# A change to a kernel

A Trainium2 kernel in raw Bass. Each change is traced through the code before it is run; then its result is given, and at the end why.

## The inputs

The reference program's inputs, by name, type and shape:

~~~text
x: float32 [64, 128, 512]
adj: float32 [64, 128, 128]
L0_gnn_n2e_q_w: float32 [512, 512]
L0_gnn_n2e_q_b: float32 [512]
L0_gnn_n2e_k_w: float32 [512, 512]
L0_gnn_n2e_k_b: float32 [512]
L0_gnn_n2e_v_w: float32 [512, 512]
L0_gnn_n2e_v_b: float32 [512]
L0_gnn_e2n_q_w: float32 [512, 512]
L0_gnn_e2n_q_b: float32 [512]
L0_gnn_e2n_k_w: float32 [512, 512]
L0_gnn_e2n_k_b: float32 [512]
L0_gnn_e2n_v_w: float32 [512, 512]
L0_gnn_e2n_v_b: float32 [512]
L0_gnn_norm1_g: float32 [512]
L0_gnn_norm1_b: float32 [512]
L0_gnn_norm2_g: float32 [512]
L0_gnn_norm2_b: float32 [512]
L0_gnn_norm3_g: float32 [512]
L0_gnn_norm3_b: float32 [512]
L0_gnn_ffn_w1: float32 [2048, 512]
L0_gnn_ffn_b1: float32 [2048]
L0_gnn_ffn_w2: float32 [512, 2048]
L0_gnn_ffn_b2: float32 [512]
~~~

## The kernel

This version passes the check below. Parts that the changes do not touch are left out, as marked.

~~~python
from contextlib import ExitStack
import concourse.bass as bass
from concourse import mybir
P = 128
D = 512
C = D // P
B = 64
T = B * P
GB = 4
GT = GB * P
NG = B // GB
H = 8
HD = D // H
FF = 4 * D
FC = FF // P
# ... lines 16 to 21 left out
F16 = mybir.dt.float16
# ... lines 23 to 36 left out
NORM_TILES = {"dve_scratch": [P, 2 + GB], "moments": [P, GB, 2], "spread": [P, GB], "rstd": [P, GB]}
def wait(engine, semaphore, value):
    if isinstance(value, int) and value <= 0:
        return
    engine.wait_ge(semaphore, value)
# ... lines 42 to 61 left out
class Shared:
    def __init__(self, nc, ctx):
        def sb(n, shape, dtype=F32):
            return ctx.enter_context(nc.sbuf_tensor(n, shape, dtype))
        def sem(n):
            return ctx.enter_context(nc.semaphore(n))
        self.weight_hi = {w: sb(f"weight_{w}_hi", [P, C, D], F32R) for w in "vkq"}
        self.weight_lo = {w: sb(f"weight_{w}_lo", [P, C, D], F32R) for w in "vkq"}
        self.source_raw = sb("source_raw", [P, C, GT])
        self.source_hi = [sb(f"source_hi{p}", [P, C, GT], F32R) for p in range(2)]
        self.source_lo = [sb(f"source_lo{p}", [P, C, GT], F32R) for p in range(2)]
        self.bias_row = sb("bias_row", [P, D])
# ... lines 74 to 84 stand in the diff
        self.feed_forward = {n: sb(f"ffn_{n}", shape) for n, shape in {"bias_1": [P, FC], "stats": [P, GB, 6], **NORM_TILES}.items()}
        self.proj_bank, self.score_bank = (
            [ctx.enter_context(nc.psum_tensor(f"{n}{i}", [P, 512], F32)) for i in range(count)]
# ... lines 88 to 94 stand in the diff
            def sb(n, shape, dtype=F32R):
                return reused.enter_context(nc.sbuf_tensor(n, shape, dtype))
            def block_of(n):
                return sb(f"{n}_hi", [P, C, D]), sb(f"{n}_lo", [P, C, D])
# ... lines 99 to 109 left out
        self.pieces = []
# ... lines 111 to 122 left out
    def load(self, sp, n):
        wait(sp, self.ready, n - 1)
        half = self.raw[:, 2 * (n % 2):2 * (n % 2) + 2, :]
        sp.dma_start(half, self.pieces[n][0]).then_inc(self.arrived[n % 2], 16)
    def high(self, act, n):
        act.wait_ge(self.arrived[n % 2], 16 * (n // 2 + 1))
        half = self.raw[:, 2 * (n % 2):2 * (n % 2) + 2, :]
        self.nc.scalar.copy(self.pieces[n][1], half).then_inc(self.hi_ready, 1)
    def low(self, dve, n):
        _, hi, lo = self.pieces[n]
# ... lines 133 to 139 stand in the diff
    def ends(group):
        return isinstance(group, int) and group == last_group
    def opens(group):
        return isinstance(group, int) and group % NG == 0 and group < last_group
    def below(group, count):
        return isinstance(group, int) and group < count
    def at(group, value):
        return isinstance(group, int) and group == value
# ... lines 148 to 151 left out
    def sb(n, shape, dtype, where):
        return where.enter_context(nc.sbuf_tensor(f"att_{n}", shape, dtype))
    def sem(n):
        return ctx.enter_context(nc.semaphore(f"att_{n}"))
    def bank(n):
        return ctx.enter_context(nc.psum_tensor(f"att_{n}", [P, 512], F32))
# ... lines 158 to 166 stand in the diff
    stats = small["stats"]
    dve_scratch, moments, spread, rstd = (small[n] for n in NORM_TILES)
    with ExitStack() as early:
        weight_raw = {w: sb(f"weight_{w}_raw", [P, C, D], F32, early) for w in "vkq"}
    with ExitStack() as reused:
# ... lines 172 to 180 left out
        adj = sb("adj", [P, GB, P], F32, reused)
        mask = sb("mask", [P, GB, P], F32, reused)
        probs = sb("probs", [P, UNIT, P], F32, reused)
        p_hi = sb("p_hi", [P, UNIT, P], F16, reused)
        p_lo = sb("p_lo", [P, UNIT, P], F16, reused)
        pt_hi = sb("pt_hi", [P, UNIT, P], F16, reused)
# ... lines 187 to 192 stand in the diff
    tokens_in = [sem(f"tokens_in{u}") for u in range(C)]
    source_in, bias_v_in = m.source_in, m.bias_row_in
    weight_hi, weight_lo = sem("weight_hi"), sem("weight_lo")
    first_source_in, first_weight_in = ([sem(f"first_{w}_in{c}") for c in range(C)] for w in ("source", "weight"))
    zeroed, sp_steps = sem("zeroed"), sem("sp_steps")
    source_hi_ready, source_ready = m.source_hi_ready, m.source_ready
    query_hi_ready, query_ready = sem("query_hi_ready"), sem("query_ready")
    key_half_ready = sem("key_half_ready")
    projected, proj_hi_ready, proj_split = sem("projected"), sem("proj_hi_ready"), sem("proj_split")
    v_middle_ready, values_ready = sem("v_middle_ready"), sem("values_ready")
    mask_ready = sem("mask_ready")
    scored, masked, exped = sem("scored"), sem("masked"), sem("exped")
    p_hi_ready, p_lo_ready, hi_turned, lo_turned = sem("p_hi_ready"), sem("p_lo_ready"), sem("hi_turned"), sem("lo_turned")
    weighed, inverted = sem("weighed"), sem("inverted")
# ... lines 207 to 213 stand in the diff
    query_view = passes[1]["query_source"].rearrange("(c p) t -> p c t", p=P)
    residual_view = residual.rearrange("(b p) d -> p b d", p=P)
    out_view = [p["out_features"].rearrange("(c p) t -> p c t", p=P) for p in passes]
    out_tokens_view = passes[1]["out_tokens"].rearrange("(b p) d -> p b d", p=P)
# ... lines 218 to 223 left out
    def pass_of(group, own):
        return group // NG if isinstance(group, int) else own
    def pair(data, u):
        return data[:, :, u * P:(u + 1) * P]
    def weight_in(sp, n, w):
        sp.dma_start(weight_raw[w][:], passes[n]["w" + w].rearrange("(c p) n -> p c n", p=P)).then_inc(weights_in[w], 16)
    def value_bias_in(sp, n):
        sp.dma_start(bias_v[:], row(passes[n]["bv"])).then_inc(bias_v_in, 16)
    def load_source(sp, g, own):
# ... lines 233 to 240 stand in the diff
        n = pass_of(g, own)
        sp.dma_start(pair(tokens, u), residual_view[:, bass.ds((g - n * NG) * GB, GB), u * P:(u + 1) * P]).then_inc(tokens_in[u], 16)
    def turn_probabilities(sp, n):
        wait(sp, weighed, n)
        sp.sem_inc(sp_steps, 1)
        sp.wait_ge(p_hi_ready, 2 * n + 2)
        sp.sem_inc(sp_steps, 1)
        sp.dma_start_transpose(pt_hi[:], p_hi[:].rearrange("p j i -> p (j i)")).then_inc(hi_turned, 16)
# ... lines 249 to 258 stand in the diff
        sp.dma_start(out_tokens_view[:, bass.ds((g - NG) * GB, GB), :], total[parity][:]).then_inc(tokens_out, 16)
    @block.sync
    def _(sp):
        value_weights = passes[0]["wv"].rearrange("(c p) n -> p c n", p=P)
        for c in range(C):
            sp.dma_start(source_raw[:, c, :], source_view[0][:, c, 0:GT]).then_inc(first_source_in[c], 16)
# ... lines 265 to 271 stand in the diff
            sp.dma_start(tile, data).then_inc(constants_in, 16)
        sp.dma_start(adj[:], passes[0]["adjacency"][:, 0:GB, :]).then_inc(adj_in, 16)
        load_source(sp, 1, 0)
        value_bias_in(sp, 0)
# ... lines 276 to 284 stand in the diff
                following = g + 1 - after * NG
                sp.wait_ge(mask_ready, g + 1)
                sp.dma_start(adj[:], passes[after]["adjacency"][:, bass.ds(following * GB, GB), :]).then_inc(adj_in, 16)
# ... lines 288 to 291 left out
            if own == 1 and after == 1:
                sp.wait_ge(query_ready, C * (g + 1 - NG))
                sp.dma_start(query_raw[:], query_view[:, :, bass.ds((g + 1 - NG) * GT, GT)]).then_inc(query_in, 16)
            if after == 2:
                sp.wait_ge(query_ready, C * NG)
                for n in range(2):
# ... lines 298 to 312 stand in the diff
                sp.wait_ge(biased, C * NG)
# ... lines 314 to 338 stand in the diff
            act.wait_ge(first_source_in[c], 16)
            nc.scalar.copy(source_hi[0][:, c, :], source_raw[:, c, :]).then_inc(source_hi_ready, 1)
            act.wait_ge(first_weight_in[c], 16)
            nc.scalar.copy(wh["v"][:, c, :], weight_raw["v"][:, c, :]).then_inc(weight_hi, 1)
        def weights_high(n, w):
            act.wait_ge(weights_in[w], 16 * n + (0 if w == "v" else 16))
            for c in range(C):
# ... lines 346 to 352 stand in the diff
            act.wait_ge(projected, n + 1)
            nc.scalar.copy(v_part[parity][0][:, b, :], value_bank(g, b)[:]).then_inc(proj_hi_ready, 1)
        def key_high(g, own, u):
            act.wait_ge(projected, key_place(g, u) + 1)
            nc.scalar.activation(k_hi[0:HD, 0, :], key_bank(u)[0:HD, :], ACT.Identity,
                                 bias=bias_k[own][0:HD, u:u + 1]).then_inc(key_half_ready, 1)
            nc.scalar.activation(k_hi[HD:P, 1, :], key_bank(u)[HD:P, :], ACT.Identity,
                                 bias=bias_k[own][HD:P, u:u + 1]).then_inc(proj_hi_ready, 1)
# ... lines 361 to 387 left out
        def body(g, parity, before, own, after):
            if ends(g):
                n = C * g - 1
                for h in range(2):
                    exponentials(n, 1, h)
# ... lines 393 to 398 stand in the diff
                first = starts(g) and u == 0
                if u == 2 and own != after:
                    act.wait_ge(projected, value_place(g, 3) + 1)
                    if after == 1:
# ... lines 403 to 414 left out
                key_high(g, own, u)
                query_high(g, own, u)
# ... lines 417 to 433 stand in the diff
                    value_high(g + 1, 1 - parity, u - 2)
            if own != after and after == 1:
# ... lines 436 to 438 left out
        over_passes(body)
    def inverse_spread(pool, g):
# ... lines 441 to 447 stand in the diff
        nc.gpsimd.memset(pool_scratch[:], 0.0).then_inc(zeroed, 1)
        pool.wait_ge(zeroed, 6)
        def value_low(g, parity, b):
# ... lines 451 to 453 left out
            nc.gpsimd.tensor_tensor(v_part[parity][2][:, b, :], v_rest[:, b % 2, :], v_part[parity][1][:, b, :],
                                    ALU.subtract).then_inc(values_ready, 1)
# ... lines 456 to 460 left out
        def split_source(g, parity, chunks):
            for c in chunks:
                pool.wait_ge(source_hi_ready, C * g + C + c + 1)
                nc.gpsimd.tensor_tensor(source_lo[1 - parity][:, c, :], source_raw[:, c, :],
                                        source_hi[1 - parity][:, c, :].bitcast(F32), ALU.subtract).then_inc(source_ready, 1)
        def add_bias(g, u):
            pool.wait_ge(tokens_in[u], 16 * g + 16)
            nc.gpsimd.tensor_tensor(pair(tokens, u), pair(tokens, u),
                                    bias_v[:, u * P:(u + 1) * P].rearrange("p (o d) -> p o d", o=1).to_broadcast([P, GB, P]),
                                    ALU.add).then_inc(biased, 1)
        value_low(0, 0, 0)
        pool.wait_ge(bias_v_in, 16)
# ... lines 473 to 481 stand in the diff
            add_bias(g, 2)
            if not starts(g):
                inverse_spread(pool, g - 1)
            value_low(g, parity, 3)
# ... lines 486 to 502 stand in the diff
        nc.vector.reciprocal(row_inverse[:, u % 2, :], row_sum[:, u % 2, :]).then_inc(inverted, 1)
        dve.wait_ge(inverted, n + 1)
# ... lines 505 to 512 stand in the diff
            b, column = j // 2, u * P + (j % 2) * HD
            here = slice(column, column + HD)
            last = nc.vector.scalar_tensor_tensor(total[parity][:, b, here], out_bank[:, j * HD:(j + 1) * HD],
                                                  row_inverse[:, u % 2, j:j + 1], tokens[:, b, here], ALU.mult, ALU.add)
        last.then_inc(summed, 1)
# ... lines 518 to 525 left out
    def _(dve):
# ... lines 527 to 530 left out
        def weights_low(n, w, chunks=range(C)):
            for c in chunks:
                dve.wait_ge(weight_hi, C * (3 * n + "vkq".index(w)) + c + 1)
                nc.vector.tensor_tensor(wl[w][:, c, :], weight_raw[w][:, c, :], wh[w][:, c, :].bitcast(F32),
                                        ALU.subtract).then_inc(weight_lo, 1)
        for c in range(C):
            dve.wait_ge(source_hi_ready, c + 1)
            nc.vector.tensor_tensor(source_lo[0][:, c, :], source_raw[:, c, :], source_hi[0][:, c, :].bitcast(F32),
                                    ALU.subtract).then_inc(source_ready, 1)
# ... lines 540 to 546 stand in the diff
            wait(dve, values_ready, GB * g + b - 1)
            nc.vector.tensor_tensor(v_rest[:, b % 2, :], value_bank(g, b)[:], v_part[parity][0][:, b, :],
                                    ALU.subtract).then_inc(proj_split, 1)
# ... lines 550 to 577 left out
        def first_queries():
            for c in range(C):
                dve.wait_ge(query_hi_ready, c + 1)
                nc.vector.tensor_tensor(query_lo[:, c, :], query_raw[:, c, :], query_hi[:, c, :].bitcast(F32),
                                        ALU.subtract).then_inc(query_ready, 1)
        def body(g, parity, before, own, after):
            if ends(g):
                n = C * g - 1
                mask_and_maximum(n, None)
                for h in range(2):
# ... lines 588 to 593 stand in the diff
                first = starts(g) and u == 0
                if first:
# ... lines 596 to 599 left out
                if u == 0:
                    dve.wait_ge(adj_in, 16 * g + 16)
                    wait(dve, masked, UNIT * C * g)
                    nc.vector.tensor_scalar(mask[:], adj[:], 0.0, MASKED, ALU.is_le, ALU.mult).then_inc(mask_ready, 1)
                    if not first:
                        value_rest(g, parity, 1)
                elif u < C - 1:
# ... lines 607 to 614 stand in the diff
                key_low(g, own, u)
                query_low(g, own, u)
                if u == 2 and own != after:
                    if after == 1:
                        weights_low(1, "v")
                    else:
                        feed_forward.low(dve, 0)
                        feed_forward.low(dve, 1)
                if u < 2:
                    if not starts(g):
# ... lines 625 to 641 stand in the diff
            pe.wait_ge(values_ready, GB * g + GB)
        wait(pe, summed, n)
        pe.wait_ge(hi_turned, 16 * (n + 1))
        pe.wait_ge(lo_turned, 16 * (n + 1))
        for j in range(UNIT):
# ... lines 647 to 651 left out
            for i, (p, value) in enumerate(products):
                last = nc.tensor.matmul(out, p, value, start=(i == 0), stop=(i == len(products) - 1))
        last.then_inc(weighed, 1)
    @block.tensor
    def _(pe):
        def parts(a, b):
            return ((a[0], b[0]), (a[0], b[1]), (a[1], b[0]))
        def project(place, bank, products, chunks=range(C)):
            if chunks[0] == 0:
                wait(pe, proj_split, place - PROJ_BANKS + 1)
            for c in chunks:
                for i, (stationary, moving) in enumerate(products(c)):
# ... lines 664 to 670 stand in the diff
            for c in range(C):
                if opens(g) and b == 0:
                    if starts(g):
                        pe.wait_ge(source_ready, c + 1)
# ... lines 675 to 682 stand in the diff
            x = [s[parity] for s in (source_hi, source_lo)]
            project(key_place(g, u) + skipped(g, u), key_bank(u), lambda c: parts([w[:, c, u * P:(u + 1) * P] for w in (wh["k"], wl["k"])],
                                                                  [s[:, c, :] for s in x]))
        def queries(g, parity, own, u):
            if u == 0:
                if own == 1:
                    pe.wait_ge(query_ready, C * (g - NG) + C)
# ... lines 690 to 693 left out
                                                                      [s[:, c, :] for s in x]))
# ... lines 695 to 701 stand in the diff
                b = 2 * h + i
                products = parts([q[:, b * P:(b + 1) * P] for q in (q_hi, q_lo)],
                                 [k[:, :, b * P:(b + 1) * P] for k in (k_hi, k_lo)])
                for n, (q, k) in enumerate(products):
                    last = nc.tensor.matmul(
# ... lines 707 to 711 left out
        def body(g, parity, before, own, after):
            if ends(g):
                return
            for u in range(C):
                keys(g, parity, own, u)
# ... lines 717 to 757 stand in the diff
def feed_forward_pass(nc, ctx, m, block, weights, attention, source, nodes, x, b2, node_gain, node_shift, gain, shift, out):
    def starts(group):
        return isinstance(group, int) and group == 0
    def ends(group):
        return isinstance(group, int) and group == NG
    def whole(group):
        return not (isinstance(group, int) and group >= NG - 1)
    def sem(n):
# ... lines 766 to 772 stand in the diff
    bias_1 = m.feed_forward["bias_1"]
    pool_scratch = m.pool_scratch
    dve_scratch, moments, spread, rstd = (m.feed_forward[n] for n in NORM_TILES)
    stats = m.feed_forward["stats"]
    up_bank = m.proj_bank[0:2]
    down_bank = m.score_bank + m.proj_bank[2:4]
    tokens_in = sem("tokens_in")
    source_in, source_hi_ready, source_ready = m.source_in, m.source_hi_ready, m.source_ready
    x_in, x_shifted = sem("x_in"), sem("x_shifted")
    before = 2 * NG
# ... lines 783 to 785 left out
    spread_ready, rstd_ready, centred = sem("spread_ready"), sem("rstd_ready"), sem("centred")
    gained, topped = sem("gained"), sem("topped")
    node_rows_in, bias_joined, scaled = sem("node_rows_in"), sem("bias_joined"), sem("scaled")
    stored, last_stored = sem("stored"), sem("last_stored")
    source_view = source.rearrange("(c p) t -> p c t", p=P)
    nodes_view = nodes.rearrange("(b p) d -> p b d", p=P)
    x_view = x.rearrange("(b p) d -> p b d", p=P)
    out_view = out.rearrange("(b p) d -> p b d", p=P)
    AHEAD = 4
# ... lines 795 to 824 stand in the diff
                load_source(g + 1)
            if not starts(g):
                wait(sp, topped, GB * (g - 1))
                sp.dma_start(x_tile[:], x_view[:, bass.ds((g - 1) * GB, GB), :]).then_inc(x_in, 16)
                if ends(g):
                    for b in range(GB):
                        sp.wait_ge(centred, GB * (g - 1) + b + 1)
# ... lines 832 to 843 left out
    def _(act):
# ... lines 845 to 848 left out
        def body(g, parity):
            for c in range(FC):
                act.wait_ge(raised, FC * g + c + 1)
                wait(act, hidden_ready, FC * g + c - 1)
                nc.scalar.activation(hidden[:, c % 2, :], up_bank[c % 2][:], ACT.Gelu,
                                     bias=bias_1[:, c:c + 1]).then_inc(activated, 1)
# ... lines 855 to 872 stand in the diff
        def finish():
            g = NG - 1
            pool.wait_ge(x_in, 16 * NG)
            for b in range(GB):
                nc.gpsimd.tensor_tensor(x_tile[:, b, :], x_tile[:, b, :], shift_row[:], ALU.add).then_inc(x_shifted, 1)
# ... lines 878 to 913 left out
    def _(dve):
# ... lines 915 to 961 left out
        def body(g, parity):
            for c in range(FC):
                if not ends(g):
                    dve.wait_ge(hidden_hi_ready, FC * g + c + 1)
                    nc.vector.tensor_tensor(hidden_lo[:, c % 2, :], hidden[:, c % 2, :], hidden_hi[:, c % 2, :].bitcast(F32),
                                            ALU.subtract).then_inc(hidden_ready, 1)
                if starts(g):
                    if AHEAD + c < len(weights.pieces):
# ... lines 970 to 977 stand in the diff
                        dve.wait_ge(lowered, GB * (g - 1) + b + 1)
                        dve.wait_ge(biased, GB * (g - 1) + b + 1)
                        nc.vector.tensor_tensor(tokens[:, b, :], down_bank[b][:], tokens[:, b, :], ALU.add).then_inc(summed, 1)
# ... lines 981 to 1006 left out
    def _(pe):
        for semaphore, value in attention["banks_free"]:
# ... lines 1009 to 1011 left out
        def up(g, parity, c):
# ... lines 1013 to 1020 left out
            for i, (w, s) in enumerate(products):
                last = nc.tensor.matmul(up_bank[c % 2][:], w, s, start=(i == 0), stop=(i == len(products) - 1))
            last.then_inc(raised, 1)
        def down(g, c):
# ... lines 1025 to 1029 left out
            for b in range(GB):
                products = parts([h[:, c % 2, b * P:(b + 1) * P] for h in (hidden_hi, hidden_lo)],
                                 [w[:, c % 4, :] for w in weights.w2[c // 4]])
                for i, (h, w) in enumerate(products):
                    last = nc.tensor.matmul(down_bank[b][:], h, w, start=(c == 0 and i == 0), stop=(c == FC - 1 and i == 2))
                if c == FC - 1:
                    last.then_inc(lowered, 1)
        def body(g, parity):
# ... lines 1038 to 1045 stand in the diff
                    attention["weigh_last"](pe, 2 + WEIGH.index(c))
                if c == 0 and not starts(g):
# ... lines 1048 to 1054 stand in the diff
        block = ctx.enter_context(nc.Block())
# ... lines 1056 to 1062 stand in the diff
    import numpy as np
    import concourse.bacc as bacc
# ... lines 1065 to 1071 left out
    x = np.ascontiguousarray(inputs["x"]).reshape(T, D)
    adj = np.asarray(inputs["adj"])
    arrays = {
        "x": x,
# ... lines 1076 to 1082 stand in the diff
            arrays[f"{side}_{p}_w"] = weights_t(f"{side}_{p}_w")
        for p in "qk":
            arrays[f"{side}_{p}_b"] = columns(f"{side}_{p}_b")
        arrays[f"{side}_v_b"] = vector(f"{side}_v_b")
# ... lines 1087 to 1096 left out
    scratch = {"edges_t": nc.dram_tensor("edges_t", (D, T), F32).ap(),
               "nodes_t": nc.dram_tensor("nodes_t", (D, T), F32).ap(),
               "nodes": nc.dram_tensor("nodes", (T, D), F32).ap()}
# ... lines 1100 to 1106 stand in the diff
    return result.results[0]["out"].reshape(B, P, D)
~~~

## The check

Each version is built for the chip and then run in the instruction-level simulator with its race detector on. The run must end, and the outputs must be finite and agree with the reference within bounds. A version can fail by a data race, a semaphore race, a deadlock, NaN or inf, wrong values, a read of memory that it has not written, or a refusal by the build. The simulator fills memory that was never written with NaN and refuses most reads of bytes that still belong to an earlier tile.

## Change 1, to the kernel above

~~~diff
--- before.py
+++ after.py
@@ -74,11 +74,11 @@
         self.gain_row = sb("gain_row", [P, D])
         self.shift_row = sb("shift_row", [P, D])
         self.normed = sb("normed", [P, GB, D])
-        self.turned = sb("turned", [P, 2, C, P])
+        self.turned = sb("turned", [P, C, 2, P])
         self.half = sb("minus_half", [P, GB])
         self.pool_scratch = sb("pool_scratch", [P, 4])
         self.attention = {n: sb(f"att_{n}", shape) for n, shape in {
-            "identity": [P, P], "bias_q0": [P, C], "bias_q1": [P, C], "bias_k0": [P, C], "bias_k1": [P, C],
+            "shift_by_mean": [P, GB], "bias_q0": [P, C], "bias_q1": [P, C], "bias_k0": [P, C], "bias_k1": [P, C],
             "gain0": [P, C], "gain1": [P, C], "shift0": [P, C], "shift1": [P, C],
             "minus_max": [P, UNIT], "row_sum": [P, 2, UNIT], "row_inverse": [P, 2, UNIT], "stats": [P, GB, C, 6],
             **NORM_TILES}.items()}
@@ -88,7 +88,7 @@
             for n, count in (("proj", PROJ_BANKS), ("score", 2)))
         self.source_in, self.source_hi_ready, self.source_ready = sem("source_in"), sem("source_hi_ready"), sem("source_ready")
         self.bias_row_in, self.norm_in = sem("bias_row_in"), sem("norm_in")
-        self.turned_out = [sem("turned_out0"), sem("turned_out1")]
+        self.turned_out = sem("turned_out")
 class FeedForwardWeights:
     def __init__(self, nc, ctx, m, w1, w2, b1):
         with ExitStack() as reused:
@@ -133,7 +133,7 @@
         dve.wait_ge(self.hi_ready, n + 1)
         half = self.raw[:, 2 * (n % 2):2 * (n % 2) + 2, :]
         self.nc.vector.tensor_tensor(lo, half, hi.bitcast(F32), ALU.subtract).then_inc(self.ready, 1)
-def attention_passes(nc, ctx, m, block, passes, feed_forward, nodes_features, residual, identity_in):
+def attention_passes(nc, ctx, m, block, passes, feed_forward, nodes_features, residual):
     last_group = 2 * NG
     def starts(group):
         return isinstance(group, int) and group == 0
@@ -158,9 +158,9 @@
     wh, wl, source_raw, source_hi, source_lo = m.weight_hi, m.weight_lo, m.source_raw, m.source_hi, m.source_lo
     bias_v, turned, half = m.bias_row, m.turned, m.half
     proj_bank, score_bank = m.proj_bank, m.score_bank
-    out_bank, turn_bank = bank("out"), bank("turn")
+    out_bank = bank("out")
     small = m.attention
-    identity, minus_max, row_sum, row_inverse = (small[n] for n in ("identity", "minus_max", "row_sum", "row_inverse"))
+    shift_by_mean, minus_max, row_sum, row_inverse = (small[n] for n in ("shift_by_mean", "minus_max", "row_sum", "row_inverse"))
     bias_q, bias_k, gain_column, shift_column = (
         [small[f"{w}{n}"] for n in range(2)] for w in ("bias_q", "bias_k", "gain", "shift"))
     pool_scratch = m.pool_scratch
@@ -187,6 +187,9 @@
         pt_lo = sb("pt_lo", [P, UNIT, P], F16, reused)
         tokens = sb("tokens", [P, GB, D], F32, reused)
         even_sum = sb("even_sum", [P, GB, D], F32, reused)
+        token_hi = sb("token_hi", [P, 2, D], F16, reused)
+        token_lo = sb("token_lo", [P, 2, D], F16, reused)
+    turned_hi, turned_lo = (data[:].bitcast(F16).rearrange("p (b c t) -> p b c t", b=2, c=C) for data in (m.gain_row, m.shift_row))
     total = [even_sum, m.normed]
     weights_in = {w: sem(f"weight_{w}_in") for w in "vkq"}
     constants_in, query_in, adj_in = sem("constants_in"), sem("query_in"), sem("adj_in")
@@ -207,7 +210,9 @@
     biased, summed, stats_ready, moments_ready = sem("biased"), sem("summed"), sem("stats_ready"), sem("moments_ready")
     spread_ready, rstd_ready = sem("spread_ready"), sem("rstd_ready")
     centred = sem("centred")
-    turned_ready, turned_copied = sem("turned_ready"), sem("turned_copied")
+    token_hi_ready, token_lo_ready = sem("token_hi_ready"), sem("token_lo_ready")
+    token_hi_turned, token_lo_turned = sem("token_hi_turned"), sem("token_lo_turned")
+    mean_scaled, turned_high, turned_whole = sem("mean_scaled"), sem("turned_high"), sem("turned_whole")
     turned_out = m.turned_out
     tokens_out = sem("tokens_out")
     source_view = [f.rearrange("(c p) t -> p c t", p=P) for f in (passes[0]["source"], passes[1]["source"], nodes_features)]
@@ -233,8 +238,7 @@
         sp.wait_ge(source_ready, C * g)
         n = pass_of(g, own)
         if n >= 1:
-            for s in turned_out:
-                sp.wait_ge(s, 32 * (g - NG + 1))
+            sp.wait_ge(turned_out, 32 * (g - NG + 1))
         sp.dma_start(source_raw[:], source_view[n][:, :, bass.ds((g - n * NG) * GT, GT)]).then_inc(source_in, 16)
     def load_tokens(sp, g, own, u):
         wait(sp, summed, C * (g - 1) + u + 1)
@@ -249,10 +253,23 @@
         sp.wait_ge(p_lo_ready, 2 * n + 2)
         sp.sem_inc(sp_steps, 1)
         sp.dma_start_transpose(pt_lo[:], p_lo[:].rearrange("p j i -> p (j i)")).then_inc(lo_turned, 16)
-    def store_turned(sp, g, own, b):
-        sp.wait_ge(turned_copied, GB * g + b + 1)
+    def turn_tokens(sp, g, q):
+        n = 2 * g + q
+        wait(sp, turned_whole, n)
+        sp.sem_inc(sp_steps, 1)
+        sp.wait_ge(token_hi_ready, n + 1)
+        sp.sem_inc(sp_steps, 1)
+        sp.dma_start_transpose(turned_hi.rearrange("p b c t -> p (b c) t"),
+                               token_hi[:].rearrange("p b d -> p (b d)")).then_inc(token_hi_turned, 16)
+        sp.wait_ge(token_lo_ready, n + 1)
+        sp.sem_inc(sp_steps, 1)
+        sp.dma_start_transpose(turned_lo.rearrange("p b c t -> p (b c) t"),
+                               token_lo[:].rearrange("p b d -> p (b d)")).then_inc(token_lo_turned, 16)
+    def store_turned(sp, g, own, q):
+        sp.wait_ge(turned_whole, 2 * g + q + 1)
         n = pass_of(g, own)
-        sp.dma_start(out_view[n][:, :, bass.ds((g - n * NG) * GT + b * P, P)], turned[:, b % 2]).then_inc(turned_out[b % 2], 16)
+        sp.dma_start(out_view[n][:, :, bass.ds((g - n * NG) * GT + q * 2 * P, 2 * P)],
+                     turned[:].rearrange("p c b t -> p c (b t)")).then_inc(turned_out, 16)
     def store_tokens(sp, g, parity):
         sp.wait_ge(centred, GB * g + GB)
         sp.sem_inc(sp_steps, 1)
@@ -265,7 +282,7 @@
             sp.dma_start(weight_raw["v"][:, c, :], value_weights[:, c, :]).then_inc(first_weight_in[c], 16)
         weight_in(sp, 0, "k")
         weight_in(sp, 0, "q")
-        for tile, data in ((identity[:], identity_in), (bias_q[0][:], passes[0]["bq"]), (bias_k[0][:], passes[0]["bk"]),
+        for tile, data in ((bias_q[0][:], passes[0]["bq"]), (bias_k[0][:], passes[0]["bk"]),
                            (bias_q[1][:], passes[1]["bq"]), (bias_k[1][:], passes[1]["bk"]),
                            (gain_column[0][:], passes[0]["gain"]), (shift_column[0][:], passes[0]["shift"]),
                            (gain_column[1][:], passes[1]["gain"]), (shift_column[1][:], passes[1]["shift"])):
@@ -276,9 +293,11 @@
         load_tokens(sp, 0, 0, 0)
         def body(g, parity, before, own, after):
             if ends(g):
-                store_turned(sp, g - 2, 1, GB - 1)
                 feed_forward.load_bias(sp)
                 turn_probabilities(sp, C * g - 1)
+                store_turned(sp, g - 2, 1, 0)
+                turn_tokens(sp, g - 2, 1)
+                store_turned(sp, g - 2, 1, 1)
                 return
             load_tokens(sp, g, own, 1)
             if not at(g, last_group - 1):
@@ -298,15 +317,14 @@
                     feed_forward.load(sp, n)
             if not starts(g):
                 turn_probabilities(sp, C * g - 1)
-            if not below(g, 2):
-                store_turned(sp, g - 2, own, 3)
             load_tokens(sp, g, own, 2)
             turn_probabilities(sp, C * g)
+            if not below(g, 2):
+                store_turned(sp, g - 2, (g - 2) // NG, 0)
+                turn_tokens(sp, g - 2, 1)
             load_tokens(sp, g, own, 3)
             load_source(sp, g + 2, own)
             turn_probabilities(sp, C * g + 1)
-            if not starts(g):
-                store_turned(sp, g - 1, before, 0)
             if own != after and after == 1:
                 sp.wait_ge(weight_lo, 4 * C)
                 sp.dma_start(query_raw[:], query_view[:, :, 0:GT]).then_inc(query_in, 16)
@@ -314,25 +332,30 @@
                 value_bias_in(sp, 1)
             if not at(g, last_group - 1):
                 load_tokens(sp, g + 1, after, 0)
+            turn_probabilities(sp, C * g + 2)
+            if not below(g, 2):
+                store_turned(sp, g - 2, (g - 2) // NG, 1)
             if not starts(g):
-                store_turned(sp, g - 1, before, 1)
-            turn_probabilities(sp, C * g + 2)
-            if not starts(g):
-                store_turned(sp, g - 1, before, 2)
+                turn_tokens(sp, g - 1, 0)
                 if before == 1:
                     store_tokens(sp, g - 1, 1 - parity)
             if after == 2:
                 for n in range(2, 4):
                     feed_forward.load(sp, n)
         over_passes(body)
-    def copy_turned(act, g, own, b):
-        own = pass_of(g, own)
-        act.wait_ge(turned_ready, GB * g + b + 1)
-        wait(act, turned_out[b % 2], 16 * (2 * g + b // 2))
+    def centre(act, g, parity, graphs):
+        act.wait_ge(mean_scaled, 2 * g + 2)
+        for b in graphs:
+            data = total[parity][:, b, :]
+            nc.scalar.activation(data, data, ACT.Identity, bias=shift_by_mean[:, b:b + 1], scale=rstd[:, b:b + 1]).then_inc(centred, 1)
+    def scale_turned(act, g, q):
+        n = 2 * g + q
+        own = g // NG
+        act.wait_ge(token_hi_turned, 16 * (n + 1))
+        wait(act, turned_out, 16 * n)
         for c in range(C):
-            last = nc.scalar.activation(turned[:, b % 2, c, :], turn_bank[:, c * P:(c + 1) * P], ACT.Identity,
-                                        bias=shift_column[own][:, c:c + 1], scale=gain_column[own][:, c:c + 1])
-        last.then_inc(turned_copied, 1)
+            nc.scalar.activation(turned[:, c, :, :], turned_hi[:, :, c, :], ACT.Identity, bias=shift_column[own][:, c:c + 1],
+                                 scale=gain_column[own][:, c:c + 1]).then_inc(turned_high, 1)
     @block.scalar
     def _(act):
         for c in range(C):
@@ -346,7 +369,7 @@
                 nc.scalar.copy(wh[w][:, c, :], weight_raw[w][:, c, :]).then_inc(weight_hi, 1)
         for w in "kq":
             weights_high(0, w)
-        act.wait_ge(constants_in, 9 * 16)
+        act.wait_ge(constants_in, 8 * 16)
         act.wait_ge(zeroed, 6)
         def value_high(g, parity, b):
             n = value_place(g, b)
@@ -393,6 +416,8 @@
                     probabilities_high(n, h)
                 feed_forward.high(act, 2)
                 feed_forward.high(act, 3)
+                scale_turned(act, g - 2, 0)
+                scale_turned(act, g - 2, 1)
                 return
             for u in range(C):
                 n = C * g + u - 1
@@ -417,17 +442,16 @@
                 if u < 2:
                     split_source(g, parity, range(2 * u, 2 * u + 2))
                 if u == 0 and not below(g, 2):
-                    copy_turned(act, g - 2, own, 3)
+                    scale_turned(act, g - 2, 0)
+                if u == 2 and not below(g, 2):
+                    scale_turned(act, g - 2, 1)
                 if u == 2 and not starts(g):
-                    copy_turned(act, g - 1, before, 0)
-                    copy_turned(act, g - 1, before, 1)
+                    centre(act, g - 1, 1 - parity, range(0, 2))
                 if u == 3:
+                    if not starts(g):
+                        centre(act, g - 1, 1 - parity, range(2, 4))
                     if own == 1 and after == 1:
                         split_queries(g + 1)
-                    if not starts(g):
-                        copy_turned(act, g - 1, before, 2)
-                    if at(g, last_group - 1):
-                        copy_turned(act, g - 1, before, 3)
                 if u < 2:
                     value_high(g, parity, u + 2)
                 elif not at(g, last_group - 1):
@@ -441,7 +465,22 @@
         pool_gate(pool, moments_ready, GB * g + GB, pool_scratch)
         nc.gpsimd.tensor_scalar(spread[:], moments[:, :, 1], EPS, None, ALU.add).then_inc(spread_ready, 1)
         pool.wait_ge(spread_ready, g + 1)
+        if not starts(g):
+            pool.wait_ge(centred, GB * g)
         nc.gpsimd.tensor_tensor(rstd[:], spread[:], half[:], ALU.pow).then_inc(rstd_ready, 1)
+        nc.gpsimd.tensor_scalar(shift_by_mean[:], moments[:, :, 0], -1.0, None, ALU.mult).then_inc(mean_scaled, 1)
+        pool.wait_ge(rstd_ready, g + 1)
+        pool.wait_ge(mean_scaled, 2 * g + 1)
+        nc.gpsimd.tensor_tensor(shift_by_mean[:], shift_by_mean[:], rstd[:], ALU.mult).then_inc(mean_scaled, 1)
+    def split_tokens(pool, g, parity, q):
+        n = 2 * g + q
+        pool.wait_ge(centred, GB * g + 2 * q + 2)
+        wait(pool, token_hi_turned, 16 * n)
+        data = total[parity][:, 2 * q:2 * q + 2, :]
+        nc.gpsimd.tensor_copy(token_hi[:], data).then_inc(token_hi_ready, 1)
+        pool.wait_ge(token_hi_ready, n + 1)
+        wait(pool, token_lo_turned, 16 * n)
+        nc.gpsimd.tensor_tensor(token_lo[:], data, token_hi[:], ALU.subtract).then_inc(token_lo_ready, 1)
     @block.gpsimd
     def _(pool):
         nc.gpsimd.memset(half[:], -0.5).then_inc(zeroed, 1)
@@ -473,9 +512,12 @@
         add_bias(0, 0)
         def body(g, parity, before, own, after):
             if ends(g):
+                split_tokens(pool, g - 2, parity, 1)
                 return
             value_low(g, parity, 1)
             split_source(g, parity, range(0, 2))
+            if not below(g, 2):
+                split_tokens(pool, g - 2, parity, 1)
             add_bias(g, 1)
             value_low(g, parity, 2)
             split_source(g, parity, range(2, 4))
@@ -486,17 +528,23 @@
             if own == 1 and after == 1:
                 split_queries(g + 1)
             add_bias(g, 3)
+            if not starts(g):
+                split_tokens(pool, g - 1, 1 - parity, 0)
             if not at(g, last_group - 1):
                 value_low(g + 1, 1 - parity, 0)
                 if own != after:
                     pool.wait_ge(bias_v_in, 16 * after + 16)
                 add_bias(g + 1, 0)
         over_passes(body)
-    def centre(dve, g, parity):
-        dve.wait_ge(rstd_ready, g + 1)
-        for b in range(GB):
-            data = total[parity][:, b, :]
-            nc.vector.tensor_scalar(data, data, moments[:, b, 0:1], rstd[:, b:b + 1], ALU.subtract, ALU.mult).then_inc(centred, 1)
+    def complete_turned(dve, g, q):
+        n = 2 * g + q
+        own = g // NG
+        dve.wait_ge(token_lo_turned, 16 * (n + 1))
+        for c in range(C):
+            dve.wait_ge(turned_high, C * n + c + 1)
+            last = nc.vector.scalar_tensor_tensor(turned[:, c, :, :], turned_lo[:, :, c, :], gain_column[own][:, c:c + 1],
+                                                  turned[:, c, :, :], ALU.mult, ALU.add)
+        last.then_inc(turned_whole, 1)
     def add_weighed(dve, g, parity, own, u):
         n = C * g + u
         dve.wait_ge(exped, UNIT * (n + 1))
@@ -505,8 +553,7 @@
         dve.wait_ge(weighed, n + 1)
         dve.wait_ge(biased, n + 1)
         if u == 0:
-            wait(dve, centred, GB * (g - 1))
-            wait(dve, turned_ready, GB * (g - 1))
+            wait(dve, token_lo_ready, 2 * (g - 1))
             if own == 1:
                 wait(dve, tokens_out, 16 * (g - 1 - NG))
         for j in range(UNIT):
@@ -540,7 +587,7 @@
             weights_low(0, "v", range(c, c + 1))
         for w in "kq":
             weights_low(0, w)
-        dve.wait_ge(constants_in, 9 * 16)
+        dve.wait_ge(constants_in, 8 * 16)
         dve.wait_ge(zeroed, 6)
         def value_rest(g, parity, b):
             dve.wait_ge(proj_hi_ready, value_place(g, b) + 1)
@@ -588,6 +635,8 @@
                     probabilities_low(n, h)
                 feed_forward.low(dve, 2)
                 feed_forward.low(dve, 3)
+                complete_turned(dve, g - 2, 0)
+                complete_turned(dve, g - 2, 1)
                 return
             for u in range(C):
                 n = C * g + u - 1
@@ -607,8 +656,6 @@
                     value_rest(g, parity, u + 1)
                 elif not at(g, last_group - 1):
                     value_rest(g + 1, 1 - parity, 0)
-                if u == 2 and not starts(g):
-                    centre(dve, g - 1, 1 - parity)
                 if not first:
                     probabilities_low(n, 0)
                     probabilities_low(n, 1)
@@ -625,17 +672,13 @@
                         add_weighed(dve, g - 1, 1 - parity, before, u + 2)
                 else:
                     add_weighed(dve, g, parity, own, u - 2)
+                if u in (0, 2) and not below(g, 2):
+                    complete_turned(dve, g - 2, u // 2)
             if own != after and after == 1:
                 weights_low(1, "k")
                 weights_low(1, "q")
                 first_queries()
         over_passes(body)
-    def turn(pe, g, parity, b):
-        pe.wait_ge(centred, GB * g + b + 1)
-        wait(pe, turned_copied, GB * g + b)
-        for c in range(C):
-            last = nc.tensor.transpose(turn_bank[:, c * P:(c + 1) * P], total[parity][:, b, c * P:(c + 1) * P], identity[:])
-        last.then_inc(turned_ready, 1)
     def weigh(pe, g, parity, u):
         n = C * g + u
         if u == 0:
@@ -664,7 +707,7 @@
                     last = nc.tensor.matmul(bank[:], stationary, moving, start=(c == 0 and i == 0), stop=(c == C - 1 and i == 2))
             if chunks[-1] == C - 1:
                 last.then_inc(projected, 1)
-        def values(g, parity, own, b, midway=None):
+        def values(g, parity, own, b):
             if b == 0 and not starts(g):
                 pe.wait_ge(source_ready, C * g + C)
             x = [s[parity] for s in (source_hi, source_lo)]
@@ -675,8 +718,6 @@
                     pe.wait_ge(weight_lo, 3 * C * own + c + 1)
                 project(value_place(g, b), value_bank(g, b), lambda c: parts([s[:, c, b * P:(b + 1) * P] for s in x],
                                                                           [w[:, c, :] for w in (wh["v"], wl["v"])]), range(c, c + 1))
-                if midway is not None and c == 1:
-                    turn(pe, *midway)
         def keys(g, parity, own, u):
             if opens(g) and u == 0:
                 pe.wait_ge(weight_lo, 3 * C * own + 2 * C)
@@ -695,7 +736,7 @@
         def scores(g, u, h):
             if starts(g) and u == 0:
                 pe.wait_ge(zeroed, 6)
-                pe.wait_ge(constants_in, 9 * 16)
+                pe.wait_ge(constants_in, 8 * 16)
             if h == 0:
                 pe.wait_ge(proj_split, query_place(g, u) + 1)
             for i in range(2):
@@ -717,41 +758,33 @@
                 queries(g, parity, own, u)
                 if u >= 2:
                     weigh(pe, g, parity, u - 2)
-                    if u == 2 and not starts(g):
-                        turn(pe, g - 1, 1 - parity, 0)
                 elif not starts(g):
                     weigh(pe, g - 1, 1 - parity, u + 2)
-                if u == 0 and not below(g, 2):
-                    turn(pe, g - 2, parity, 3)
-                if u == 3 and not starts(g):
-                    turn(pe, g - 1, 1 - parity, 2)
                 if u < 2:
                     values(g, parity, own, u + 2)
                 elif not at(g, last_group - 1):
-                    values(g + 1, 1 - parity, after, u - 2, (g - 1, 1 - parity, 1) if u == 2 and not starts(g) else None)
-                if at(g, last_group - 1):
-                    if u == 2:
-                        turn(pe, g - 1, 1 - parity, 1)
-                    if u == 3:
-                        turn(pe, g - 1, 1 - parity, 3)
+                    values(g + 1, 1 - parity, after, u - 2)
                 scores(g, u, 0)
                 scores(g, u, 1)
         over_passes(body)
     final = last_group - 1
     def store_final_tokens(sp):
         store_tokens(sp, final, 1)
-        sp.wait_ge(turned_ready, GB * last_group)
+        sp.wait_ge(token_lo_ready, 2 * last_group)
         sp.wait_ge(tokens_out, 16 * NG)
     return {
         "weigh_last": lambda pe, u: weigh(pe, final, 1, u),
-        "turn": lambda pe, b: turn(pe, final, 1, b),
-        "copy_turned": lambda act, b: copy_turned(act, final, 1, b),
-        "store": lambda sp, b: store_turned(sp, final, 1, b),
+        "split_tokens": lambda pool, q: split_tokens(pool, final, 1, q),
+        "turn_tokens": lambda sp, q: turn_tokens(sp, final, q),
+        "scale_turned": lambda act, q: scale_turned(act, final, q),
+        "complete_turned": lambda dve, q: complete_turned(dve, final, q),
+        "store": lambda sp, q: store_turned(sp, final, 1, q),
         "store_tokens": store_final_tokens,
         "add_last": lambda dve, u: add_weighed(dve, final, 1, 1, u),
-        "centre": lambda dve: centre(dve, final, 1),
+        "centre": lambda act: centre(act, final, 1, range(GB)),
         "inverse_spread": lambda pool: inverse_spread(pool, final),
-        "early_tokens_stored": (tokens_out, 16 * (NG - 1)),
+        "early_tokens_free": ((tokens_out, 16 * (NG - 1)), (token_hi_turned, 32 * last_group), (token_lo_turned, 32 * last_group)),
+        "turned_whole": (turned_whole, 2 * last_group),
         "banks_free": ((proj_split, PROJ * last_group), (masked, UNIT * C * last_group)),
         "residual_biased": (biased, GB * last_group),
     }
@@ -766,7 +799,7 @@
         return ctx.enter_context(nc.semaphore(f"ffn_{n}"))
     source_raw, source_hi, source_lo = m.source_raw, m.source_hi, m.source_lo
     bias_2, node_gain_row, shift_row, half = m.bias_row, m.gain_row, m.shift_row, m.half
-    gain_row = m.turned[:, 0].rearrange("p c t -> p (c t)")
+    gain_row = m.turned[:, 0:2].rearrange("p c b t -> p (c b t)")
     x_tile = weights.raw
     hidden, hidden_hi, hidden_lo = weights.hidden, weights.hidden_hi, weights.hidden_lo
     tokens = m.normed
@@ -795,30 +828,34 @@
     LAST_MOMENTS = ((0, 0), (0, 1), (1, 0), (0, 2), (1, 1), (0, 3), (1, 2), (1, 3))
     WEIGH = (0, 2)
     CENTRE = 4
-    TURNS = 8
+    TURNS = (6, 8)
     SPLIT = 8
     @block.sync
     def _(sp):
         sp.wait_ge(*attention["residual_biased"])
         sp.dma_start(bias_2[:], row(b2)).then_inc(m.bias_row_in, 16)
+        def load_source(g):
+            wait(sp, source_ready, C * (before + g))
+            sp.wait_ge(m.turned_out, 32 * (NG + g + 1))
+            sp.dma_start(source_raw[:], source_view[:, :, bass.ds(g * GT, GT)]).then_inc(source_in, 16)
+        for n in range(AHEAD, len(weights.pieces) - 2):
+            weights.load(sp, n)
+            if n == AHEAD + 6:
+                attention["turn_tokens"](sp, 0)
+        attention["store"](sp, 0)
+        attention["turn_tokens"](sp, 1)
+        for n in range(len(weights.pieces) - 2, len(weights.pieces)):
+            weights.load(sp, n)
+        attention["store"](sp, 1)
+        sp.wait_ge(*attention["turned_whole"])
         for tile, data in ((node_gain_row[:], row(node_gain)), (shift_row[:], row(node_shift))):
             sp.dma_start(tile, data).then_inc(node_rows_in, 16)
-        def load_source(g):
-            wait(sp, source_ready, C * (before + g))
-            for s in m.turned_out:
-                sp.wait_ge(s, 32 * (NG + g + 1))
-            sp.dma_start(source_raw[:], source_view[:, :, bass.ds(g * GT, GT)]).then_inc(source_in, 16)
-        for n in range(AHEAD, len(weights.pieces)):
-            weights.load(sp, n)
-        for b in range(GB):
-            attention["store"](sp, b)
         attention["store_tokens"](sp)
         def body(g, parity):
             if isinstance(g, int) and g == 1:
                 sp.wait_ge(bias_joined, 1)
                 sp.wait_ge(weights.ready, len(weights.pieces))
-                for stores in m.turned_out:
-                    sp.wait_ge(stores, 32 * before)
+                sp.wait_ge(m.turned_out, 32 * before)
                 for tile, data in ((gain_row, row(gain)), (shift_row[:], row(shift))):
                     sp.dma_start(tile, data).then_inc(m.norm_in, 16)
             if whole(g) and not starts(g):
@@ -855,18 +892,23 @@
                 hidden_high(g, c)
                 if starts(g) and AHEAD + c < len(weights.pieces):
                     if AHEAD + c == len(weights.pieces) - 2:
-                        act.wait_ge(*attention["early_tokens_stored"])
+                        for semaphore, value in attention["early_tokens_free"]:
+                            act.wait_ge(semaphore, value)
                     weights.high(act, AHEAD + c)
                 if SPLIT <= c < SPLIT + C and whole(g):
                     if c == SPLIT:
                         act.wait_ge(source_in, 16 * (before + g) + 16)
                     nc.scalar.copy(source_hi[1 - parity][:, c - SPLIT, :], source_raw[:, c - SPLIT, :]).then_inc(source_hi_ready, 1)
-                if starts(g) and TURNS <= c < TURNS + GB:
-                    attention["copy_turned"](act, c - TURNS)
+                if starts(g) and c == CENTRE:
+                    attention["centre"](act)
+                if starts(g) and c in TURNS:
+                    attention["scale_turned"](act, TURNS.index(c))
         over_groups(act, body)
     @block.gpsimd
     def _(pool):
         attention["inverse_spread"](pool)
+        for q in range(2):
+            attention["split_tokens"](pool, q)
         pool.wait_ge(m.bias_row_in, 3 * 16)
         pool.wait_ge(node_rows_in, 2 * 16)
         nc.gpsimd.tensor_tensor(bias_2[:], bias_2[:], shift_row[:], ALU.add).then_inc(bias_joined, 1)
@@ -970,8 +1012,8 @@
                         weights.low(dve, AHEAD + c)
                     if c in WEIGH:
                         attention["add_last"](dve, 2 + WEIGH.index(c))
-                    if c == CENTRE:
-                        attention["centre"](dve)
+                    if c in TURNS:
+                        attention["complete_turned"](dve, TURNS.index(c))
                     continue
                 if c == 0:
                     for b in range(GB):
@@ -1038,8 +1080,6 @@
             for c in range(FC):
                 if not ends(g):
                     up(g, parity, c)
-                if starts(g) and TURNS <= c < TURNS + GB:
-                    attention["turn"](pe, c - TURNS)
                 if c > 0 and not ends(g):
                     down(g, c - 1)
                 if starts(g) and c in WEIGH:
@@ -1048,7 +1088,7 @@
                     down(g - 1, FC - 1)
         over_groups(pe, body)
         body(NG, 0)
-def build(nc, xt, x, adj_t, adj, ident, n2e, e2n, ffn, scratch, out):
+def build(nc, xt, x, adj_t, adj, n2e, e2n, ffn, scratch, out):
     with ExitStack() as ctx:
         m = Shared(nc, ctx)
         weights = FeedForwardWeights(nc, ctx, m, ffn["w1"], ffn["w2"], ffn["b1"])
@@ -1056,7 +1096,7 @@
         last_norm = attention_passes(nc, ctx, m, block, (
             {"source": xt, "adjacency": adj_t, "out_features": scratch["edges_t"], **n2e},
             {"source": scratch["edges_t"], "query_source": xt, "adjacency": adj, "out_features": scratch["nodes_t"],
-             "out_tokens": scratch["nodes"], **e2n}), weights, scratch["nodes_t"], x, ident)
+             "out_tokens": scratch["nodes"], **e2n}), weights, scratch["nodes_t"], x)
         feed_forward_pass(nc, ctx, m, block, weights, last_norm, scratch["nodes_t"], scratch["nodes"], x,
                           ffn["b2"], ffn["node_gain"], ffn["node_shift"], ffn["gain"], ffn["shift"], out)
 def kernel(**inputs):
@@ -1076,7 +1116,6 @@
         "x_t": np.ascontiguousarray(x.T),
         "adj_nodes": np.ascontiguousarray(adj.transpose(1, 0, 2)),
         "adj_edges": np.ascontiguousarray(adj.transpose(2, 0, 1)),
-        "identity": np.eye(P, dtype=np.float32),
     }
     for side, norm in (("n2e", "norm1"), ("e2n", "norm2")):
         for p in "qkv":
@@ -1100,7 +1139,7 @@
     def side(s):
         names = {"wq": "q_w", "wk": "k_w", "wv": "v_w", "bq": "q_b", "bk": "k_b", "bv": "v_b", "gain": "norm_g", "shift": "norm_b"}
         return {role: a[f"{s}_{n}"] for role, n in names.items()}
-    build(nc, a["x_t"], a["x"], a["adj_edges"], a["adj_nodes"], a["identity"], side("n2e"), side("e2n"),
+    build(nc, a["x_t"], a["x"], a["adj_edges"], a["adj_nodes"], side("n2e"), side("e2n"),
           {"w1": a["w1"], "b1": a["b1"], "w2": a["w2"], "b2": a["b2"],
            "node_gain": a["node_norm_g"], "node_shift": a["node_norm_b"], "gain": a["norm_g"], "shift": a["norm_b"]}, scratch, out)
     result = run_bass_kernel_spmd(nc, [{f"in_{n}": v for n, v in arrays.items()}], core_ids=[0])
~~~

### Trace

1. The hunks in order.
   - `turned` becomes `[P, C, 2, P]`. `identity` gives way to `shift_by_mean` `[P, GB]`. `turned_out` becomes one semaphore.
   - PSUM `turn_bank` goes. F16 `token_hi`/`token_lo` come in `reused`. `turned_hi`/`turned_lo` are F16 views of `gain_row`/`shift_row`.
   - New semaphores: token, `mean_scaled`, `turned_high`, `turned_whole`.
   - SP: `turn_tokens`; `store_turned` per half group q; the `constants_in` list shrinks.
   - ACT: `centre` (moved from DVE) and `scale_turned`. Pool: `shift_by_mean` and `split_tokens`. DVE: `complete_turned`; `centre` goes. PE: `turn` goes.
   - Feed-forward: same pieces, `TURNS = (6, 8)`, later row loads, `early_tokens_free`. The identity input goes.

2. Shapes. `turned_hi`: 512 fp32 = 2048 bytes = 1024 F16 = 2·4·128. The transpose input is `token_hi` as `[P, 1024]`, and block j = 4b+c lands as `[feature, j, token]`, the form `pt_hi[:]` takes with its eight blocks. Source and destination are 2-byte SBUF, issued from SP, as the Trainium skill's DMA page demands. All transposes are on SP, so one stream. The size-changing `bitcast(F16)` relies on the builder and is not printed elsewhere; it stays a small risk.

3. Arithmetic. ACT gives `x*rstd + (-mean*rstd)`. Then `hi*gain + shift`, then `lo*gain` is added. Two F16 parts hold about 22 bits. `store_turned` writes columns `q*2*P` onward, b·P+t inside, matching `total[:, 2q+b]`. `constants_in`: eight tuples remain, and all three waits say `8 * 16`.

4. Does `g // NG` as a list index break? `over_passes(body)` takes no engine, unlike `over_groups(act, body)`, and its lines are left out. With integer groups g=16 gives (14)//16 = 0, correct. Nothing printed shows a register there.

5. Removing DVE `centre` removes DVE's `rstd_ready` wait. Can DVE overwrite `moments` for group g while Pool still reads it for g-1? Pool reads group g-1's in body g. DVE can write group g's only after `add_weighed(g, 3)`, in body g+1 at u=1. At u=0 of that body `complete_turned(g-1, 0)` waits `token_lo_turned`, which follows `token_lo_ready`, which follows `centred`, which follows `mean_scaled` 2(g-1)+2. The last Pool read of `moments` precedes that. For group 1: body 2, `below(2, 2)` false, so the wait exists. For group 31: the `ends` body completes group 30 first. Closed.

6. `rstd` and `shift_by_mean` are overwritten only after `centred >= GB*g`, all of g-1. Pool's own read-after-write is fenced by `rstd_ready` and `mean_scaled` 2g+1. ACT's wait on 2g+2 covers `rstd` through Pool's wait.

7. `total` reuse. `add_weighed(g, 0)` waits `token_lo_ready` 2(g-1), i.e. both halves of g-2, the same parity. That implies `centred` of g-2. The node store is still held by `tokens_out`. Closed.

8. `turned` and the transposed views. `scale_turned` n waits `turned_out` 16n; store n is issued after `turned_whole` n+1, which follows scale n. So one store is in flight and the single semaphore has no ambiguous count. `turn_tokens` n waits `turned_whole` n, which DVE raises after waiting every `turned_high`, so ACT's reads of `turned_hi` are over too. Each DMA semaphore has one transfer outstanding. `token_hi` is rewritten after `token_hi_turned` 16n (and its Pool read is earlier on the same engine, with that engine having waited `token_lo_turned` only for the lo tile).

9. Correction to step 8: does the new `tensor_copy` into `token_hi` race the earlier Pool subtract reading it? Before split n, `centred` and the hi transpose are waited; the subtract n-1 is not explicitly. Both instructions use the same partitions per Q7 core; the skill says a core takes N+1 as it finishes its share of N, so each core's read is over. For q=0 of the next group, `centred` is from ACT, whose u=2 `scale_turned` precedes it but for an older half. The detector question is whether same-engine WAR counts. `value_low`-style Pool reuse is partly left out, and the skill's warning concerns reads of partitions another core wrote. So program order covers this WAR.

10. Steady-state order, body 5. ACT u=0 `scale_turned(3,0)` needs `turn_tokens(3,0)`, at the end of SP body 4, which needs Pool split(3,0) after `centre(3, 0..1)` in ACT body 4 u=2. SP `store_turned(3,0)` needs DVE u=0; it sits after `turn_probabilities(20)`, whose inputs come at ACT/DVE u=1. `turn_tokens(3,1)` needs Pool split(3,1), which comes after `value_low(5,1)` and `split_source(0..1)`. ACT u=2 `scale_turned(3,1)` needs that turn and store(3,0). ACT `centre(4)` needs Pool `inverse_spread(4)`, which needs DVE moments and `centred` 16, done in body 4. DVE u=2 `add_weighed(5,0)` needs `values_ready` after that inverse. No cycle.

11. Last body, g=32. SP `turn_probabilities(127)` waits `weighed` 127, which PE raises at feed-forward c=0 (`weigh_last` 2). Does PE need DVE or ACT beyond their new blocking calls? `summed` 126 came in body 31, and `feed_forward.high/low` 2, 3 are issued before `scale_turned`/`complete_turned`. PE advances, SP stores (30,0), turns (30,1) from Pool's split in `ends`, and stores (30,1). The waits inside `up` are left out.

12. Feed-forward, with 16 pieces inferred from eight blocks in halves (lines left out). SP load(10) needs `ready` 9, DVE c=4. ACT centres at c=4 after issuing piece 8; Pool splits; SP turns 62. ACT and DVE at c=6 finish turn 62. Load 11 feeds c=7, 12 feeds c=8. After load 13, store 0 and turn 63, which c=8 consumes. Load 14 follows, and ACT c=10 waits 32·32 = 1024 on both turn semaphores, already reachable. No cycle.

13. Aliases at the end. `node_gain_row` and `shift_row` are loaded after `turned_whole` 64, so the F16 views are dead. Pool takes its splits before waiting `node_rows_in`. `gain_row` over `turned[:, 0:2]` is 4·... rather 2·2·128 = 512 values, loaded after `turned_out` 1024. `m.normed` is held by `token_lo_ready` 64 before SP goes on. The last two pieces, which share `even_sum` space, also wait for the token turns.

14. Space. `reused` grows by 4 KiB and `identity` frees 512 bytes; lines 99–109 and 172–180 are left out, so neither the total nor the exact overlap with the pieces can be formed. PSUM loses one bank.

15. Legality. Pool touches only SBUF; F16 in DVE/ACT inputs is an ordinary converted read; pointer scalars are fp32; PE has no new operand. `load_source` counts 32 per group on one semaphore: two stores of 16, matching.

16. Forecast: no fault was found on printed lines. The riskiest access is the `moments` overwrite without `rstd_ready`, closed by `dve.wait_ge(token_lo_turned, 16 * (n + 1))`. The remaining doubts are the bitcast and unseen layout. The version should pass.

Verdict before the run: it passes the check (chance of passing: 77 in 100).

### Result

The version failed with a data race.

~~~text
RaceCondition: Single-core race (core 0)
WRITE(att_token_hi) without proper synchronization with prior op READ(att_token_hi) which is Pool instruction #825, but this WRITE is only synchronized with Pool instructions through #824.
Prior Instruction I-8431 :  PL TensorTensor wait:S[att_token_lo_turned]>=960 out=[dt.float16@att_token_lo_set:[[1024, 128], [1, 1024]]] in=[dt.float32@att_even_sum_set:[[2048, 128], [1, 1024]], dt.float16@att_token_hi_set:[[1024, 128], [1, 1024]]] op=AluOpType.subtract  update:S[att_token_lo_ready]++1
Current Instruction I-8434 :  PL TensorCopy wait:S[att_token_hi_turned]>=976 out=[dt.float16@att_token_hi_set:[[1024, 128], [1, 1024]]] in=[dt.float32@att_even_sum_set+1024:[[2048, 128], [1, 1024]]]  update:S[att_token_hi_ready]++1
  Fi
~~~

## Trying a fix

Step 9 raised this pair and wrongly let program order cover it. I-8431, Pool #825, is the `split_tokens` subtract with `token_lo_turned` at 960 = 16*60, so n=60 (g=30, q=0); it still reads `token_hi`. I-8434 is the copy that waits `token_hi_turned` 976 = 16*61, so n=61. That wait orders only the earlier transpose of `token_hi`; `centred` says nothing of the subtract, and Pool's known progress stops at #824. The change's new `split_tokens` body lacks a wait on `token_lo_ready` n, which the subtract itself raises. The message is cut after "Fi". Put before the copy, that wait covers every call, including the adjacent feed-forward splits 62 and 63.

~~~diff
--- before.py
+++ after.py
@@ -477,4 +477,5 @@
         pool.wait_ge(centred, GB * g + 2 * q + 2)
         wait(pool, token_hi_turned, 16 * n)
+        wait(pool, token_lo_ready, n)
         data = total[parity][:, 2 * q:2 * q + 2, :]
         nc.gpsimd.tensor_copy(token_hi[:], data).then_inc(token_hi_ready, 1)
~~~

Subtract n-1 raises `token_lo_ready` to n, so copy n can no longer overwrite `token_hi` during that read. The increment comes from an earlier Pool instruction, whose own waits stand before it in the queue, so no cycle is added; `wait` skips n=0. No space or other count changes. The remaining risk is a second fault in the final group or in aliases with left-out lines, which the stop at n=61 could hide. Chance of passing: 76 in 100.

The patched version passed the check.

The pass confirms that the `token_lo_ready` wait removes the reported race. It does not show splits 62 and 63 failing without it, and the patched version was not run on a chip. The cause says the wait "orders only the earlier transpose"; it also reaches the earlier copy through `token_hi_ready`.

## Why change 1 failed

The check's rule here: a Pool write over bytes that an earlier Pool instruction reads needs a wait reaching that reader or a later Pool compute instruction, or an explicit drain between the two. Before the change PE transposed `total`, without `token_hi`.

On the chip, both instructions cover the same 128 partitions, and the Trainium skill's GPSIMD page says a core starts an instruction after finishing its share of the one before. By that order each core has read its share of `token_hi` before it rewrites it, so the wait answers the check's rule and not a fault on the chip.

The trace in hindsight. Step 8 had already set the read aside as "earlier on the same engine". Step 9 found the exact pair, "the subtract n-1 is not explicitly", then closed it with "program order covers this WAR". It carried the per-core order, a fact about the chip, over to a check that demands a wait or an explicit drain between the two. The check states a race detector, and the printed `pool.wait_ge(mean_scaled, 2 * g + 1)` shows the code fencing Pool against itself elsewhere. Following `token_hi_turned` back to `token_hi_ready` would have shown that it stops at the copy.

Step 9's remark on q = 0 settles nothing: the `scale_turned` that precedes `centre` waits for the hi transpose of the half just before, so it reaches that half's copy and not its subtract. On printed lines, those splits are ordered already by `pool.wait_ge(spread_ready, g + 1)` in `inverse_spread`, a wait on a Pool instruction later than the previous subtract.

Step 9 did not run the adjacent cases. Body 31 ends with split (30, 0), because `if not at(g, last_group - 1):` skips the rest, and the `ends` body starts at once with split (30, 1). Split 63 in `for q in range(2):` has the same gap; the failing run stopped before it, and the wait in the patched version covers it. Step 16 then rested on step 9.

To carry over. When a scratch tile on Pool is written, read by a later Pool instruction and then rewritten, check that a wait before the rewrite reaches the last reader or a later Pool compute instruction, or that an explicit drain stands between; a wait that reaches only the producer or a DMA that follows the producer is not enough. Test it where two uses stand back to back.
